# Reordering of the steady-state step on the Pool, Activation, Vector and Tensor queues, with paired layer-norm statistics and a split SiLU gate

A Trainium2 kernel in raw Bass, reviewed for correctness before it was run.

## The reference

~~~python
import numpy as np
import jax
import jax.numpy as jnp
def _softmax(x, axis=-1):
    return jax.nn.softmax(x, axis=axis)
def _gelu(x):
    return jax.nn.gelu(x, approximate=True)
def _silu(x):
    return jax.nn.silu(x)
def _sigmoid(x):
    return jax.nn.sigmoid(x)
def _layernorm(x, axis=-1, eps=1e-05):
    m = jnp.mean(x, axis=axis, keepdims=True)
    v = jnp.var(x, axis=axis, keepdims=True)
    return (x - m) / jnp.sqrt(v + eps)
def _scatter_add(tgt, idx, src, axis=0):
    return tgt.at[idx].add(src)
def _segment_sum(src, seg, n):
    return jax.ops.segment_sum(src, seg, n)
kernel_name = 'mk_sandwich_d1_jaxref_r8_deb0f5'
def setup_inputs(seed: int=0):
    np.random.seed(seed)
    _w = jnp.asarray
    def _L0_attn_setup():
        import jax, jax.numpy as jnp
        import numpy as np
        B, S, H = (4, 512, 128)
        GAMMA = 0.96875
        def decay_mask(seq_len, gamma, dtype=jnp.float32):
            i = jnp.arange(seq_len)[:, None]
            j = jnp.arange(seq_len)[None, :]
            exp = (i - j).astype(dtype)
            return jnp.where(i >= j, jnp.power(jnp.asarray(gamma, dtype), exp), jnp.zeros((), dtype))
        key = jax.random.key(seed)
        ks = jax.random.split(key, 6)
        sc = 1.0 / np.sqrt(H)
        return {'x': jax.random.normal(ks[0], (B, S, H), dtype=jnp.float32), 'Wq': jax.random.normal(ks[1], (H, H), dtype=jnp.float32) * sc, 'bq': jax.random.normal(ks[2], (H,), dtype=jnp.float32) * 0.01, 'Wk': jax.random.normal(ks[3], (H, H), dtype=jnp.float32) * sc, 'bk': jax.random.normal(ks[4], (H,), dtype=jnp.float32) * 0.01, 'Wv': jax.random.normal(ks[5], (H, H), dtype=jnp.float32) * sc}
    _L0_attn_in = _L0_attn_setup()
    def _L0_ffn_setup():
        import jax, jax.numpy as jnp
        import numpy as np
        D_IN, D_HID = (128, 512)
        def _ternary(key, shape):
            return jax.random.randint(key, shape, -1, 2).astype(jnp.float32)
        def _tlin(x, w, s):
            return jnp.einsum('bsi,oi->bso', x, w) * s
        key = jax.random.key(seed)
        ks = jax.random.split(key, 12)
        inv = lambda fan: 1.0 / np.sqrt(fan).astype(np.float32)
        return {'x': jax.random.normal(ks[0], (4, 256, D_IN), dtype=jnp.float32), 'w1_w': _ternary(ks[1], (D_HID, D_IN)), 'w1_s': jax.random.uniform(ks[2], (D_HID,), dtype=jnp.float32) * inv(D_IN), 'w2_w': _ternary(ks[3], (D_HID, D_IN)), 'w2_s': jax.random.uniform(ks[4], (D_HID,), dtype=jnp.float32) * inv(D_IN), 'h1_w': _ternary(ks[5], (D_HID, D_HID)), 'h1_s': jax.random.uniform(ks[6], (D_HID,), dtype=jnp.float32) * inv(D_HID), 'h2_w': _ternary(ks[7], (D_HID, D_HID)), 'h2_s': jax.random.uniform(ks[8], (D_HID,), dtype=jnp.float32) * inv(D_HID), 'w3_w': _ternary(ks[9], (D_IN, D_HID)), 'w3_s': jax.random.uniform(ks[10], (D_IN,), dtype=jnp.float32) * inv(D_HID)}
    _L0_ffn_in = _L0_ffn_setup()
    _d = {'L0_attn_x': _L0_attn_in['x'], 'L0_attn_Wq': _L0_attn_in['Wq'], 'L0_attn_bq': _L0_attn_in['bq'], 'L0_attn_Wk': _L0_attn_in['Wk'], 'L0_attn_bk': _L0_attn_in['bk'], 'L0_attn_Wv': _L0_attn_in['Wv'], 'L0_ffn_w1_w': _L0_ffn_in['w1_w'], 'L0_ffn_w1_s': _L0_ffn_in['w1_s'], 'L0_ffn_w2_w': _L0_ffn_in['w2_w'], 'L0_ffn_w2_s': _L0_ffn_in['w2_s'], 'L0_ffn_h1_w': _L0_ffn_in['h1_w'], 'L0_ffn_h1_s': _L0_ffn_in['h1_s'], 'L0_ffn_h2_w': _L0_ffn_in['h2_w'], 'L0_ffn_h2_s': _L0_ffn_in['h2_s'], 'L0_ffn_w3_w': _L0_ffn_in['w3_w'], 'L0_ffn_w3_s': _L0_ffn_in['w3_s']}
    _x0 = _d['L0_attn_x']
    _d['L0_attn_x'] = jax.random.normal(jax.random.fold_in(jax.random.key(seed), 1), (8, 1024, 128), dtype=_x0.dtype)
    del _x0
    return _d
def reference(L0_attn_x, L0_attn_Wq, L0_attn_bq, L0_attn_Wk, L0_attn_bk, L0_attn_Wv, L0_ffn_w1_w, L0_ffn_w1_s, L0_ffn_w2_w, L0_ffn_w2_s, L0_ffn_h1_w, L0_ffn_h1_s, L0_ffn_h2_w, L0_ffn_h2_s, L0_ffn_w3_w, L0_ffn_w3_s):
    def _L0_attn_ref(x, Wq, bq, Wk, bk, Wv):
        import jax, jax.numpy as jnp
        import numpy as np
        B, S, H = (4, 512, 128)
        GAMMA = 0.96875
        def decay_mask(seq_len, gamma, dtype=jnp.float32):
            i = jnp.arange(seq_len)[:, None]
            j = jnp.arange(seq_len)[None, :]
            exp = (i - j).astype(dtype)
            return jnp.where(i >= j, jnp.power(jnp.asarray(gamma, dtype), exp), jnp.zeros((), dtype))
        seq_len = x.shape[1]
        q = jnp.einsum('bsh,oh->bso', x, Wq) + bq
        k = jnp.einsum('bsh,oh->bso', x, Wk) + bk
        v = jnp.einsum('bsh,oh->bso', x, Wv)
        D = decay_mask(seq_len, GAMMA, x.dtype)
        scores = jnp.einsum('bqh,bkh->bqk', q, k) * D[None]
        return jnp.einsum('bqk,bkh->bqh', scores, v)
    def _L0_ffn_ref(x, w1_w, w1_s, w2_w, w2_s, h1_w, h1_s, h2_w, h2_s, w3_w, w3_s):
        import jax, jax.numpy as jnp
        import numpy as np
        D_IN, D_HID = (128, 512)
        def _ternary(key, shape):
            return jax.random.randint(key, shape, -1, 2).astype(jnp.float32)
        def _tlin(x, w, s):
            return jnp.einsum('bsi,oi->bso', x, w) * s
        h = jax.nn.silu(_tlin(x, w1_w, w1_s)) * _tlin(x, w2_w, w2_s)
        h = jax.nn.gelu(_tlin(h, h1_w, h1_s), approximate=False)
        h = jax.nn.gelu(_tlin(h, h2_w, h2_s), approximate=False)
        return _tlin(h, w3_w, w3_s)
    x = L0_attn_x
    x = x + _layernorm(_L0_attn_ref(_layernorm(x, axis=-1), L0_attn_Wq, L0_attn_bq, L0_attn_Wk, L0_attn_bk, L0_attn_Wv), axis=-1)
    x = x + _layernorm(_L0_ffn_ref(_layernorm(x, axis=-1), L0_ffn_w1_w, L0_ffn_w1_s, L0_ffn_w2_w, L0_ffn_w2_s, L0_ffn_h1_w, L0_ffn_h1_s, L0_ffn_h2_w, L0_ffn_h2_s, L0_ffn_w3_w, L0_ffn_w3_s), axis=-1)
    return x
_drawn_inputs = setup_inputs
def setup_inputs(seed=0):
    import zlib
    import numpy as np
    out = dict(_drawn_inputs(seed))
    spreads = {}
    factors = {'L0_attn_bq': 6.818, 'L0_attn_bk': 8.0}
    for name, (base, spread) in spreads.items():
        noise = np.random.default_rng([zlib.crc32(name.encode()), seed]).standard_normal(out[name].shape)
        drawn = base * np.exp(spread * noise) if base else spread * noise
        out[name] = jnp.asarray(drawn.astype(out[name].dtype))
    for name, factor in factors.items():
        out[name] = (out[name] * factor).astype(out[name].dtype)
    return out
~~~

## The kernel before

This version passed the check below.

Parts that the change does not touch are left out, as marked.

~~~python
from contextlib import ExitStack
import numpy as np
import concourse.bass as bass
from concourse import mybir
F32 = mybir.dt.float32
F32R = mybir.dt.float32r
I32 = mybir.dt.int32
ALU = mybir.AluOpType
ACT = mybir.ActivationFunctionType
P = 128
EPS = 1e-5
GAMMA = 0.96875
CHUNKS = 4
TOK = CHUNKS * P
C_IDENT, C_TRI, C_GS, C_IGS2, C_EPS2 = 0, P, 2 * P, 2 * P + 1, 2 * P + 2
C_COLS = 2 * P + 3
A_Q, A_K, A_V, A_BQ, A_BK = 0, P, 2 * P, 3 * P, 3 * P + 1
A_COLS = 3 * P + 2
def decay_tables():
    j = np.arange(P, dtype=np.float64)
    gs = GAMMA ** ((P - 1 - j) / 2)
    table = np.zeros((P, C_COLS), np.float64)
# ... lines 23 to 28 left out
def sandwich(nc, x_dram, table_dram, attn_w_dram, ffn_w_dram, scales_dram, out_dram, hidden):
    K = hidden // P
    TILES = x_dram.shape[0] // TOK
# ... lines 32 to 36 left out
    W_COLS = W_3 + K * P
    S_1, S_2, S_H1, S_H2, S_3 = 0, K, 2 * K, 3 * K, 4 * K
    S_COLS = 4 * K + 1
    PIECES = [(W_1, W_H1), (W_H1, W_H2), (W_H2, W_3), (W_3, W_COLS)]
    x_tiles = x_dram.rearrange("(t c p) h -> t p c h", c=CHUNKS, p=P)
    out_tiles = out_dram.rearrange("(t c p) h -> t p c h", c=CHUNKS, p=P)
    with ExitStack() as ctx:
        def sb(name, shape, dt=F32):
            return ctx.enter_context(nc.sbuf_tensor(name, shape, dt))
        def sem(name):
            return ctx.enter_context(nc.semaphore(name))
        def bank(name):
            return ctx.enter_context(nc.psum_tensor(name, [P, TOK], F32))
# ... lines 50 to 141 left out
        LAST = (TILES // 2 - 1, 1)
# ... lines 143 to 145 left out
        def wait(eng, semaphore, value):
            if not isinstance(value, int) or value > 0:
                eng.wait_ge(semaphore, value)
        def by_itself(eng, turns):
            eng.sem_inc(turns, 1)
        def steps(run_body, fori):
# ... lines 152 to 157 left out
            run_body((TILES // 2 - 1, 1), attend=False, gated=False)
        def chunk(c):
            return slice(c * P, (c + 1) * P)
        def flat(t):
            return t[:].rearrange("p c h -> p (c h)")
        POOL_PIECES, DVE_PIECES = (2, 3), (0, 1)
# ... lines 164 to 169 left out
        def _(sp):
            def load(tile, q):
                wait(sp, x1_done, count((q - 1, tile)))
                sp.dma_start(x_in[tile][:], x_tiles[q * 2 + tile]).then_inc(x_loaded[tile], 16)
            def store(b, q):
                wait(sp, result_done, count((q, b)))
# ... lines 176 to 194 left out
        def _(pool):
            def inverse_root(tile, i):
                wait(pool, ln_stats[i], count(tile, 3))
                nc.gpsimd.tensor_tensor(rstd[:, i, :], var_eps[:, i, :], neg_half[:], ALU.pow).then_inc(ln_rstd[i], 1)
            def round_hi(out, in_, done):
                by_itself(pool, pool_turns)
                nc.gpsimd.tensor_scalar(out, in_, 1.0, 1.0, ALU.mult, ALU.mult).then_inc(done, 1)
            def xs_rounded(tile):
                wait(pool, xs_done, count(tile))
# ... lines 204 to 213 left out
            def silu_rounded(tile, m):
                wait(pool, silu_done, count(tile, K, m + 1))
                wait(pool, h1_ps, count(before(tile), K))
                round_hi(ha_hi[:, m, :], h_a[m % 2][:], ha_hi_done)
            def gelu_low(tile, m, layer):
                hi, lo, hi_done, lo_done = ((hb_hi, hb_lo, hb_hi_done, hb_lo_done) if layer == 1
                                            else (hc_hi, hc_lo, hc_hi_done, hc_lo_done))
                wait(pool, hi_done, count(tile, K, m + 1))
                nc.gpsimd.tensor_tensor(lo[:, m, :], h_g[m % 2][:], hi[:, m, :].bitcast(F32), ALU.subtract).then_inc(lo_done, 1)
            def residual1(tile):
                b = tile[1]
                wait(pool, attn_n_done, count(tile))
                wait(pool, x1_late_done, count((tile[0] - 1, b)))
                nc.gpsimd.tensor_tensor(x1[b][:], attn_n[:], x_in[b][:], ALU.add).then_inc(x1_done, 1)
            def keep_x1(tile):
                wait(pool, result_done, count(before(tile)))
                by_itself(pool, pool_turns)
                nc.gpsimd.tensor_scalar(flat(x1_late), flat(x1[tile[1]]), 1.0, 1.0, ALU.mult, ALU.mult).then_inc(x1_late_done, 1)
            def residual2(tile):
                q, b = tile
                wait(pool, ffn_n_done, count(tile))
                wait(pool, x1_late_done, count(tile))
                if not isinstance(q, int) or q > 0:
                    wait(pool, stored[b], q * 16)
                nc.gpsimd.tensor_tensor(result[b][:], ffn_n[:], x1_late[:], ALU.add).then_inc(result_done, 1)
            def body(tile, attend=True, gated=True):
                ahead2, ahead1 = (tile[0] + 1, tile[1]), after(tile)
                finish = not (isinstance(tile[0], int) and tile == (0, 0))
                if finish and gated:
                    inverse_root(ahead1, 1)
                if attend:
                    inverse_root(ahead2, 0)
                gelu_low(tile, 0, 1)
                if attend:
                    xs_rounded(ahead2)
                if finish and gated:
                    residual1(ahead1)
                gelu_low(tile, 1, 1)
                gelu_low(tile, 2, 1)
                if gated:
                    inverse_root(ahead1, 2)
                if finish:
                    inverse_root(before(tile), 3)
                if attend:
                    state_rounded(ahead2)
                if finish:
                    residual2(before(tile))
                keep_x1(tile)
                if attend:
                    scores_rounded(ahead2)
                gelu_low(tile, 0, 2)
                if gated:
                    silu_rounded(ahead1, 0)
                    silu_rounded(ahead1, 1)
                gelu_low(tile, 1, 2)
                if gated:
                    silu_rounded(ahead1, 2)
                    silu_rounded(ahead1, 3)
                gelu_low(tile, 2, 2)
            pool.wait_ge(dve_setup, 1)
            t0, t1 = (0, 0), (0, 1)
            inverse_root(t0, 0)
            xs_rounded(t0)
            inverse_root(t1, 0)
            state_rounded(t0)
            scores_rounded(t0)
            xs_rounded(t1)
            inverse_root(t0, 1)
            state_rounded(t1)
            residual1(t0)
            scores_rounded(t1)
            inverse_root(t0, 2)
            for i in POOL_PIECES:
                split_low(pool, nc.gpsimd, i)
# ... lines 288 to 296 left out
        def _(act):
            def xsT_rounded(tile, banks=ps_att):
                wait(act, xsT_done, count(tile))
                wait(act, scores_ps, count(before(tile)))
                nc.scalar.activation(xsT_hi[:], banks[0][:], ACT.Copy).then_inc(xsT_hi_done, 1)
            def y_rounded(tile, banks=ps_att):
                wait(act, y_ps, count(tile))
                wait(act, r_ps, count(before(tile)))
                nc.scalar.activation(y_hi[:], banks[0][:], ACT.Copy).then_inc(y_hi_done, 1)
            def r_rounded(tile, banks=ps_att):
                wait(act, r_ps, count(tile))
                wait(act, attn_ps, count(before(tile)))
                nc.scalar.activation(r_hi[:], banks[0][:], ACT.Copy).then_inc(r_hi_done, 1)
            def x2T_rounded(tile):
                wait(act, x2T_ps, count(tile))
                wait(act, z_ps, count(before(tile), K))
                nc.scalar.activation(x2T_hi[:], ps_att[0][:], ACT.Copy).then_inc(x2T_hi_done, 1)
            def normalise(i, source, out, done):
                for c in range(CHUNKS):
                    last = nc.scalar.activation(out[:, c, :], source[:, chunk(c)], ACT.Identity,
                                                bias=neg_mr[:, i, c:c + 1], scale=rstd[:, i, c:c + 1])
                last.then_inc(done, 1)
            def attn_normed(tile, banks=ps_att):
                wait(act, ln_bias[1], count(tile))
                wait(act, x1_done, count(before(tile)))
                normalise(1, banks[1], attn_n, attn_n_done)
            def ffn_scaled(tile):
                wait(act, w3_ps, count(tile))
                wait(act, ffn_ps, count(before(tile)))
                nc.scalar.activation(ffnT[:], ps_z[0][1][:], ACT.Identity, scale=scales[:, S_3:S_3 + 1]).then_inc(ffnT_done, 1)
            def ffn_normed(tile):
                wait(act, ln_bias[3], count(tile))
                wait(act, result_done, count(before(tile)))
                normalise(3, ps_z[0][0], ffn_n, ffn_n_done)
            def tanh_half(tile, m):
                wait(act, z_ps, count(tile, K, m + 1))
                wait(act, gate_done, count(tile, K, m - 1))
                nc.scalar.activation(tanh_z[m % 2][:], ps_z[m % 2][0][:], ACT.Tanh,
                                     scale=half_s1[:, m:m + 1]).then_inc(tanh_done, 1)
            def gelu(tile, m, layer):
                if layer == 1:
                    ps_ready, freed = h1_ps, (1, tile) if m >= 2 else (2, before(tile))
                    readers, out, s, done, hi_done = (h2_ps, count(before(tile), K)), hb_hi, S_H1, gelu1_done, hb_hi_done
                else:
                    ps_ready, freed = h2_ps, (2, tile) if m >= 2 else (1, tile)
                    readers, out, s, done, hi_done = (w3_ps, count(before(tile))), hc_hi, S_H2, gelu2_done, hc_hi_done
                s_m = scales[:, s + m:s + m + 1]
                wait(act, ps_ready, count(tile, K, m + 1))
                wait(act, *low_done(*freed, (m - 2) % K))
                nc.scalar.activation(h_g[m % 2][:], ps_h[m % 2][:], ACT.Gelu, scale=s_m).then_inc(done, 1)
                wait(act, *readers)
                nc.scalar.activation(out[:, m, :], ps_h[m % 2][:], ACT.Gelu, scale=s_m).then_inc(hi_done, 1)
            def body(tile, attend=True, gated=True):
                ahead2, ahead1 = (tile[0] + 1, tile[1]), after(tile)
                finish = not (isinstance(tile[0], int) and tile == (0, 0))
                gelu(tile, 0, 1)
                if finish:
                    ffn_scaled(before(tile))
                if finish and gated:
                    attn_normed(ahead1)
                gelu(tile, 1, 1)
                gelu(tile, 2, 1)
                if attend:
                    xsT_rounded(ahead2)
                gelu(tile, 3, 1)
                if attend:
                    y_rounded(ahead2)
                if finish:
                    ffn_normed(before(tile))
                gelu(tile, 0, 2)
                if gated:
                    x2T_rounded(ahead1)
                gelu(tile, 1, 2)
                if gated:
                    tanh_half(ahead1, 0)
                    tanh_half(ahead1, 1)
                if attend:
                    r_rounded(ahead2)
                gelu(tile, 2, 2)
                if gated:
                    tanh_half(ahead1, 2)
                    tanh_half(ahead1, 3)
                gelu(tile, 3, 2)
            def w_rounded(i):
                lo, hi = PIECES[i]
                act.wait_ge(w_in[i], 16)
                nc.scalar.activation(w_hi[:, lo:hi], w_raw[:, lo:hi], ACT.Copy).then_inc(w_hi_done, 1)
            act.dma_start(table[:], table_dram).then_inc(table_in, 16)
            act.dma_start(scales[:], scales_dram).then_inc(scales_in, 16)
            act.wait_ge(dve_setup, 2)
            nc.scalar.activation(warm[:], ones[:], ACT.Gelu).then_inc(act_setup, 1)
            t0, t1 = (0, 0), (0, 1)
            xsT_rounded(t0)
            y_rounded(t0)
# ... lines 391 to 403 left out
                act.wait_ge(act_setup, i + 2)
                nc.scalar.activation(w_abs[:, 0:hi - lo], w_lo[:, lo:hi].bitcast(F32), ACT.Abs,
                                     accum_out=lo_sums[:, i:i + 1]).then_inc(act_setup, 1)
            x2T_rounded(t0)
            attn_normed(t1, ps_h)
            act.wait_ge(act_setup, 2)
            for m in range(K):
                tanh_half((0, 0), m)
            steps(body, act.Fori)
            last = (TILES // 2 - 1, 1)
            ffn_scaled(last)
            ffn_normed(last)
        @block.vector
        def _(dve):
            sub, mult, add = ALU.subtract, ALU.mult, ALU.add
            def layer_stats(tile, i, source):
                for c in range(CHUNKS):
                    last = nc.vector.bn_stats(stats[:, i, c, :], source(c))
                last.then_inc(ln_stats[i], 1)
                dve.wait_ge(ln_stats[i], count(tile, 3, 1))
                by_itself(dve, dve_turns)
                for c in range(CHUNKS):
                    last = nc.vector.bn_aggr(mean_var[:, i, c, :], stats[:, i, c, :])
                last.then_inc(ln_stats[i], 1)
                dve.wait_ge(ln_stats[i], count(tile, 3, 2))
                eps = table[:, C_EPS2:C_EPS2 + 1] if i == 1 else eps_col[:]
                factor = table[:, C_IGS2:C_IGS2 + 1] if i == 0 else ones[:]
                nc.vector.tensor_scalar(var_eps[:, i, :], mean_var[:, i, :, 1], eps, factor, add, mult).then_inc(ln_stats[i], 1)
            def norm_bias(tile, i):
                wait(dve, ln_rstd[i], count(tile))
                nc.vector.scalar_tensor_tensor(neg_mr[:, i, :], mean_var[:, i, :, 0], -1.0, rstd[:, i, :], mult, mult).then_inc(ln_bias[i], 1)
            def lo_part(out, full, hi, done):
                nc.vector.tensor_tensor(out, full, hi.bitcast(F32), sub).then_inc(done, 1)
            def x_stats(tile):
                q, b = tile
                wait(dve, x_loaded[b], (q + 1) * 16)
                layer_stats(tile, 0, lambda c: x_in[b][:, c, :])
            def xs_normed(tile):
                b = tile[1]
                wait(dve, ln_rstd[0], count(tile))
                wait(dve, xs_hi_done, count(before(tile)))
                wait(dve, xs_lo_done, count(before(tile)))
                wait(dve, xsT_done, count(before(tile)))
                for c in range(CHUNKS):
                    last = nc.vector.tensor_scalar(xs[:, c, 0:P - 1], x_in[b][:, c, 0:P - 1], mean_var[:, 0, c, 0:1],
                                                   rstd[:, 0, c:c + 1], sub, mult)
                last.then_inc(xs_done, 1)
            def xs_low(tile):
                wait(dve, xs_hi_done, count(tile))
                lo_part(flat(xs_lo), flat(xs), flat(xs_hi), xs_lo_done)
            def xsT_low(tile, banks=ps_att):
                wait(dve, xsT_hi_done, count(tile))
                lo_part(xsT_lo[:], banks[0][:], xsT_hi[:], xsT_lo_done)
            def state_chain(tile, banks=ps_att):
                b = tile[1]
                wait(dve, outer_ps, count(tile))
                wait(dve, state_hi_done, count(before(tile)))
                wait(dve, state_lo_done, count(before(tile)))
                for c in range(CHUNKS):
                    if c < CHUNKS - 1:
                        out = state[b][:, c + 1, :]
                    else:
                        out = state[1][:, 0, :] if b == 0 else sink[:]
                    wait(dve, state_done, count(tile, CHUNKS, c))
                    nc.vector.scalar_tensor_tensor(out, state[b][:, c, :], G128, banks[1][:, chunk(c)], mult, add).then_inc(state_done, 1)
            def state_low(tile):
                wait(dve, state_hi_done, count(tile))
                wait(dve, r_ps, count(before(tile)))
                lo_part(flat(state_lo), flat(state[tile[1]]), flat(state_hi), state_lo_done)
            def y_low(tile, banks=ps_att):
                wait(dve, y_hi_done, count(tile))
                lo_part(y_lo[:], banks[0][:], y_hi[:], y_lo_done)
            def scores_masked(tile, banks=ps_att):
                wait(dve, scores_ps, count(tile))
                wait(dve, scores_hi_done, count(before(tile)))
                wait(dve, scores_lo_done, count(before(tile)))
                tri = table[:, None, C_TRI:C_TRI + P].to_broadcast([P, CHUNKS, P])
                nc.vector.tensor_tensor(scores[:].rearrange("p (c i) -> p c i", c=CHUNKS),
                                        banks[1][:].rearrange("p (c i) -> p c i", c=CHUNKS), tri, mult).then_inc(scores_done, 1)
            def scores_low(tile):
                wait(dve, scores_hi_done, count(tile))
                wait(dve, r_ps, count(before(tile)))
                lo_part(scores_lo[:], scores[:], scores_hi[:], scores_lo_done)
            def r_low(tile, banks=ps_att):
                wait(dve, r_hi_done, count(tile))
                lo_part(r_lo[:], banks[0][:], r_hi[:], r_lo_done)
            def attn_stats(tile, banks=ps_att):
                wait(dve, attn_ps, count(tile))
                layer_stats(tile, 1, lambda c: banks[1][:, chunk(c)])
            def x1_stats(tile):
                wait(dve, x1_done, count(tile))
                layer_stats(tile, 2, lambda c: x1[tile[1]][:, c, :])
            def x2_normed(tile):
                wait(dve, ln_rstd[2], count(tile))
                wait(dve, x2T_ps, count(before(tile)))
                for c in range(CHUNKS):
                    last = nc.vector.tensor_scalar(x2[:, c, :], x1[tile[1]][:, c, :], mean_var[:, 2, c, 0:1],
                                                   rstd[:, 2, c:c + 1], sub, mult)
                last.then_inc(x2_done, 1)
            def x2T_low(tile):
                wait(dve, x2T_hi_done, count(tile))
                lo_part(x2T_lo[:], ps_att[0][:], x2T_hi[:], x2T_lo_done)
            def silu_gate(tile, m):
                wait(dve, tanh_done, count(tile, K, m + 1))
                wait(dve, silu_done, count(tile, K, m - 1))
                nc.vector.scalar_tensor_tensor(gate[m % 2][:], tanh_z[m % 2][:], 1.0, ps_z[m % 2][0][:], add, mult).then_inc(gate_done, 1)
                wait(dve, gate_done, count(tile, K, m + 1))
                wait(dve, ha_hi_done, count(tile, K, m - 1))
                wait(dve, ha_lo_done, count(tile, K, m - 1))
                nc.vector.scalar_tensor_tensor(h_a[m % 2][:], gate[m % 2][:], silu_s[:, m:m + 1], ps_z[m % 2][1][:], mult, mult).then_inc(silu_done, 1)
            def ha_low(tile, m):
                wait(dve, ha_hi_done, count(tile, K, m + 1))
                lo_part(ha_lo[:, m, :], h_a[m % 2][:], ha_hi[:, m, :], ha_lo_done)
            def gelu_low(tile, m, layer):
                hi, lo, hi_done, lo_done = ((hb_hi, hb_lo, hb_hi_done, hb_lo_last) if layer == 1
                                            else (hc_hi, hc_lo, hc_hi_done, hc_lo_last))
                wait(dve, hi_done, count(tile, K, m + 1))
                lo_part(lo[:, m, :], h_g[m % 2][:], hi[:, m, :], lo_done)
            def ffn_stats(tile):
                wait(dve, ffn_ps, count(tile))
                layer_stats(tile, 3, lambda c: ps_z[0][0][:, chunk(c)])
            def body(tile, attend=True, gated=True):
                ahead2, ahead1 = (tile[0] + 1, tile[1]), after(tile)
                finish = not (isinstance(tile[0], int) and tile == (0, 0))
                if finish and gated:
                    attn_stats(ahead1)
                if attend:
                    x_stats(ahead2)
                if finish and gated:
                    norm_bias(ahead1, 1)
                if attend:
                    xs_normed(ahead2)
                    xs_low(ahead2)
                if gated:
                    x1_stats(ahead1)
                if attend:
                    xsT_low(ahead2)
                if finish:
                    ffn_stats(before(tile))
                gelu_low(tile, 3, 1)
                if attend:
                    y_low(ahead2)
                if finish:
                    norm_bias(before(tile), 3)
                if attend:
                    state_chain(ahead2)
                if gated:
                    x2_normed(ahead1)
                if attend:
                    state_low(ahead2)
                    scores_masked(ahead2)
                if gated:
                    x2T_low(ahead1)
                if attend:
                    scores_low(ahead2)
                if gated:
                    silu_gate(ahead1, 0)
                    silu_gate(ahead1, 1)
                    ha_low(ahead1, 0)
                    ha_low(ahead1, 1)
                if attend:
                    r_low(ahead2)
                if gated:
                    silu_gate(ahead1, 2)
                    silu_gate(ahead1, 3)
                    ha_low(ahead1, 2)
                    ha_low(ahead1, 3)
                gelu_low(tile, 3, 2)
            nc.vector.memset(neg_half[:], -0.5).then_inc(dve_setup, 1)
            nc.vector.memset(ones[:], 1.0).then_inc(dve_setup, 1)
            nc.vector.memset(eps_col[:], EPS).then_inc(dve_setup, 1)
            nc.vector.memset(state[0][:, 0, :], 0.0).then_inc(dve_setup, 1)
            dve.wait_ge(attn_in, 16)
            for w, col, bias in ((wq_aug, A_Q, A_BQ), (wk_aug, A_K, A_BK)):
                nc.vector.tensor_copy(w[:, P - 1:P], attn_w[:, bias:bias + 1]).then_inc(dve_setup, 1)
                nc.vector.tensor_scalar(w[:, 0:P - 1], attn_w[:, col:col + P - 1], attn_w[:, col + P - 1:col + P],
                                        None, sub).then_inc(dve_setup, 1)
            nc.vector.tensor_scalar(wv_aug[:], attn_w[:, A_V:A_V + P], attn_w[:, A_V + P - 1:A_V + P],
                                    None, sub).then_inc(dve_setup, 1)
            dve.wait_ge(table_in, 16)
            for c in range(CHUNKS):
                nc.vector.tensor_copy(xs[:, c, P - 1:P], table[:, C_GS:C_GS + 1]).then_inc(dve_setup, 1)
            x_stats((0, 0))
            dve.wait_ge(dve_setup, 9 + CHUNKS)
            dve.wait_ge(pe_setup, 2)
            nc.vector.tensor_copy(a_hi[:], ps_z[1][0][:, 0:P]).then_inc(dve_setup, 1)
            nc.vector.tensor_copy(v_hi[:], ps_z[1][1][:, 0:P]).then_inc(dve_setup, 1)
            dve.wait_ge(dve_setup, 11 + CHUNKS)
            nc.vector.tensor_tensor(a_lo[:], ps_z[1][0][:, 0:P], a_hi[:].bitcast(F32), sub).then_inc(dve_setup, 1)
            nc.vector.tensor_tensor(v_lo[:], ps_z[1][1][:, 0:P], v_hi[:].bitcast(F32), sub).then_inc(dve_setup, 1)
            t0, t1 = (0, 0), (0, 1)
            xs_normed(t0)
            x_stats(t1)
            xs_low(t0)
            xsT_low(t0)
            state_chain(t0)
            y_low(t0)
            xs_normed(t1)
            state_low(t0)
            scores_masked(t0)
            scores_low(t0)
            split_low(dve, nc.vector, DVE_PIECES[0])
            r_low(t0)
            xs_low(t1)
            xsT_low(t1, ps_h)
            attn_stats(t0)
            state_chain(t1, ps_h)
            norm_bias(t0, 1)
            y_low(t1, ps_h)
            state_low(t1)
            split_low(dve, nc.vector, DVE_PIECES[1])
            x1_stats(t0)
            scores_masked(t1, ps_h)
            scores_low(t1)
            x2_normed(t0)
            r_low(t1, ps_h)
            x2T_low(t0)
            attn_stats(t1, ps_h)
            norm_bias(t1, 1)
            dve.wait_ge(act_setup, len(PIECES) + 2)
            nc.vector.reduce_sum(lo_sum[:], lo_sums[:], axis=mybir.AxisListType.X).then_inc(dve_setup, 1)
            nc.vector.tensor_tensor(silu_s[:], half_s1[:], scales[:, S_2:S_2 + K], mult).then_inc(dve_setup, 1)
            dve.wait_ge(pe_setup, 3)
            nc.vector.tensor_copy(flag[0:1, :], ps_z[1][0][0:1, 0:1]).then_inc(dve_setup, 1)
            dve.wait_ge(dve_setup, 15 + CHUNKS)
            for m in range(K):
                silu_gate((0, 0), m)
                ha_low((0, 0), m)
            steps(body, dve.Fori)
            last = (TILES // 2 - 1, 1)
            ffn_stats(last)
            norm_bias(last, 3)
        @block.tensor
        def _(pe):
            def product(out, left, right, start, stop, exact=False):
                terms = [(0, 0), (0, 1)] if exact else [(0, 0), (0, 1), (1, 0)]
                for n, (i, j) in enumerate(terms):
                    last = nc.tensor.matmul(out, left[i], right[j], start=start and n == 0,
                                            stop=stop and n == len(terms) - 1)
                return last
            def cut(pair, *index):
                return [t[index] for t in pair]
            every = slice(None)
            def transpose4(out, source):
                for c in range(CHUNKS):
                    last = nc.tensor.transpose(out[:, chunk(c)], source(c), table[:, C_IDENT:C_IDENT + P])
                return last
            def xs_transposed(tile, banks=ps_att):
                wait(pe, xs_done, count(tile))
                if banks is ps_att:
                    wait(pe, r_lo_done, count(before(tile)))
                transpose4(banks[0], lambda c: xs[:, c, :]).then_inc(xsT_done, 1)
            def outer_products(tile, banks=ps_att):
                wait(pe, xs_lo_done, count(tile))
                if banks is ps_att:
                    wait(pe, attn_n_done, count(before(tile)))
                for c in range(CHUNKS):
                    x_c = cut((xs_hi, xs_lo), every, c, every)
                    last = product(banks[1][:, chunk(c)], x_c, x_c, True, True)
                last.then_inc(outer_ps, 1)
            def queries(tile, banks=ps_att):
                wait(pe, xsT_lo_done, count(tile))
                product(banks[0][:], [a_hi[:], a_lo[:]], [xsT_hi[:], xsT_lo[:]], True, True).then_inc(y_ps, 1)
            def score_blocks(tile, banks=ps_att):
                wait(pe, y_lo_done, count(tile))
                wait(pe, state_done, count(tile, CHUNKS))
# ... lines 670 to 672 left out
                last.then_inc(scores_ps, 1)
            def retained(tile, banks=ps_att):
                wait(pe, scores_lo_done, count(tile))
                wait(pe, state_lo_done, count(tile))
# ... lines 677 to 684 left out
                last.then_inc(r_ps, 1)
            def values(tile, banks=ps_att):
                wait(pe, r_lo_done, count(tile))
                for c in range(CHUNKS):
                    last = product(banks[1][:, chunk(c)], cut((r_hi, r_lo), every, chunk(c)), [v_hi[:], v_lo[:]], True, True)
                last.then_inc(attn_ps, 1)
            def x2_transposed(tile, behind=True):
                wait(pe, x2_done, count(tile))
                wait(pe, *((y_lo_done, count(after(tile))) if behind else (r_lo_done, count(tile))))
                transpose4(ps_att[0], lambda c: x2[:, c, :]).then_inc(x2T_ps, 1)
            def weight(column, m, k=0):
                at = column + k * hidden + m * P
                return [w_hi[:, at:at + P], w_lo[:, at:at + P]]
            def ffn_parts(exact):
                def gated_layer(tile, m):
# ... lines 700 to 705 left out
                    last.then_inc(z_ps, 1)
                def hidden_layer(tile, m, layer):
                    if layer == 1:
                        parts, column, done = (ha_hi, ha_lo), W_H1, h1_ps
                        freed = (hb_hi_done, tile) if m >= 2 else (hc_hi_done, before(tile))
                    else:
                        parts, column, done = (hb_hi, hb_lo), W_H2, h2_ps
                        freed = (hc_hi_done, tile) if m >= 2 else (hb_hi_done, tile)
                    if layer == 1 and m < 2 and isinstance(tile[0], int) and tile == (0, 0):
                        wait(pe, *[(r_lo_done, 2), (attn_n_done, 2)][m])
                    wait(pe, freed[0], count(freed[1], K, (m - 2) % K + 1))
                    for k in range(K):
                        if m == 0:
                            wait(pe, *((ha_lo_done, count(tile, K, k + 1)) if layer == 1 else low_done(1, tile, k)))
                        last = product(ps_h[m % 2][:], weight(column, m, k), cut(parts, every, k, every), k == 0, k == K - 1, exact)
                    last.then_inc(done, 1)
                def last_layer(tile):
                    wait(pe, silu_done, count(after(tile), K, 3) if tile is not LAST else TILES * K)
                    for k in range(K):
                        wait(pe, *low_done(2, tile, k))
                        at = W_3 + k * P
                        last = product(ps_z[0][1][:], [w_hi[:, at:at + P], w_lo[:, at:at + P]],
                                       cut((hc_hi, hc_lo), every, k, every), k == 0, k == K - 1, exact)
                    last.then_inc(w3_ps, 1)
                def ffn_transposed(tile):
                    wait(pe, ffnT_done, count(tile))
                    transpose4(ps_z[0][0], lambda c: ffnT[:, chunk(c)]).then_inc(ffn_ps, 1)
                def body(tile, attend=True, gated=True):
                    ahead2, ahead1 = (tile[0] + 1, tile[1]), after(tile)
                    finish = not (isinstance(tile[0], int) and tile == (0, 0))
                    hidden_layer(tile, 0, 1)
                    if finish:
                        last_layer(before(tile))
                    hidden_layer(tile, 1, 1)
                    hidden_layer(tile, 2, 1)
                    if finish:
                        ffn_transposed(before(tile))
                    if attend:
                        xs_transposed(ahead2)
                    hidden_layer(tile, 3, 1)
                    if attend:
                        queries(ahead2)
                        outer_products(ahead2)
                    hidden_layer(tile, 0, 2)
                    if attend:
                        score_blocks(ahead2)
                    if gated:
                        x2_transposed(ahead1, behind=attend)
                    hidden_layer(tile, 1, 2)
                    if gated:
                        gated_layer(ahead1, 0)
                        gated_layer(ahead1, 1)
                    if attend:
                        retained(ahead2)
                    hidden_layer(tile, 2, 2)
                    if gated:
                        gated_layer(ahead1, 2)
                        gated_layer(ahead1, 3)
                    if attend:
                        values(ahead2)
                    hidden_layer(tile, 3, 2)
                for m in range(K):
                    gated_layer((0, 0), m)
                steps(body, pe.Fori)
                last_layer(LAST)
                ffn_transposed(LAST)
            pe.wait_ge(dve_setup, 9)
            pe.wait_ge(table_in, 16)
            nc.tensor.matmul(ps_z[1][0][:, 0:P], wq_aug[:], wk_aug[:], start=True, stop=True).then_inc(pe_setup, 1)
            nc.tensor.transpose(ps_z[1][1][:, 0:P], wv_aug[:], table[:, C_IDENT:C_IDENT + P]).then_inc(pe_setup, 1)
            t0, t1 = (0, 0), (0, 1)
            xs_transposed(t0)
# ... lines 778 to 786 left out
            score_blocks(t1, ps_h)
            x2_transposed(t0, behind=False)
            retained(t1, ps_h)
            values(t1, ps_h)
            pe.wait_ge(dve_setup, 14 + CHUNKS)
            nc.tensor.matmul(ps_z[1][0][0:1, 0:1], lo_sum[:], ones[:], start=True, stop=True).then_inc(pe_setup, 1)
            pe.wait_ge(dve_setup, 16 + CHUNKS)
            any_lo = pe.value_load(flag[0:1, 0:1].bitcast(I32))
# ... lines 795 to 798 left out
def kernel(**inputs):
# ... lines 800 to 818 left out
    args = [nc.dram_tensor(n, v.shape, F32, kind="ExternalInput").ap() for n, v in arrays.items()]
    out = nc.dram_tensor("out_0", (batch * seq, d), F32, kind="ExternalOutput").ap()
# ... lines 821 to 824 left out
~~~

## The change

The change shortens stalls in the software-pipelined body by moving independent steps between a producer and its consumer on four engines. On the Vector engine two layer-norm statistics now share one `layer_stats` call, so the stages of one norm fill the completion wait of the other. The SiLU step is split into `silu_gate` and `silu_times`, so two gates run before their multiplies. The Tensor, Activation and Pool orders are shifted to match, with hidden-layer and GELU work placed ahead of attention steps that would wait.

~~~diff
--- before.py
+++ after.py
@@ -255,22 +255,22 @@
                 if finish:
                     inverse_root(before(tile), 3)
                 if attend:
                     state_rounded(ahead2)
+                gelu_low(tile, 0, 2)
                 if finish:
                     residual2(before(tile))
                 keep_x1(tile)
                 if attend:
                     scores_rounded(ahead2)
-                gelu_low(tile, 0, 2)
+                gelu_low(tile, 1, 2)
                 if gated:
                     silu_rounded(ahead1, 0)
                     silu_rounded(ahead1, 1)
-                gelu_low(tile, 1, 2)
+                gelu_low(tile, 2, 2)
                 if gated:
                     silu_rounded(ahead1, 2)
                     silu_rounded(ahead1, 3)
-                gelu_low(tile, 2, 2)
             pool.wait_ge(dve_setup, 1)
             t0, t1 = (0, 0), (0, 1)
             inverse_root(t0, 0)
             xs_rounded(t0)
@@ -354,26 +354,25 @@
                     ffn_scaled(before(tile))
                 if finish and gated:
                     attn_normed(ahead1)
                 gelu(tile, 1, 1)
+                if attend:
+                    xsT_rounded(ahead2)
                 gelu(tile, 2, 1)
-                if attend:
-                    xsT_rounded(ahead2)
                 gelu(tile, 3, 1)
                 if attend:
                     y_rounded(ahead2)
                 if finish:
                     ffn_normed(before(tile))
                 gelu(tile, 0, 2)
+                gelu(tile, 1, 2)
                 if gated:
                     x2T_rounded(ahead1)
-                gelu(tile, 1, 2)
-                if gated:
                     tanh_half(ahead1, 0)
                     tanh_half(ahead1, 1)
+                gelu(tile, 2, 2)
                 if attend:
                     r_rounded(ahead2)
-                gelu(tile, 2, 2)
                 if gated:
                     tanh_half(ahead1, 2)
                     tanh_half(ahead1, 3)
                 gelu(tile, 3, 2)
@@ -415,30 +414,35 @@
             ffn_normed(last)
         @block.vector
         def _(dve):
             sub, mult, add = ALU.subtract, ALU.mult, ALU.add
-            def layer_stats(tile, i, source):
-                for c in range(CHUNKS):
-                    last = nc.vector.bn_stats(stats[:, i, c, :], source(c))
-                last.then_inc(ln_stats[i], 1)
-                dve.wait_ge(ln_stats[i], count(tile, 3, 1))
-                by_itself(dve, dve_turns)
-                for c in range(CHUNKS):
-                    last = nc.vector.bn_aggr(mean_var[:, i, c, :], stats[:, i, c, :])
-                last.then_inc(ln_stats[i], 1)
-                dve.wait_ge(ln_stats[i], count(tile, 3, 2))
-                eps = table[:, C_EPS2:C_EPS2 + 1] if i == 1 else eps_col[:]
-                factor = table[:, C_IGS2:C_IGS2 + 1] if i == 0 else ones[:]
-                nc.vector.tensor_scalar(var_eps[:, i, :], mean_var[:, i, :, 1], eps, factor, add, mult).then_inc(ln_stats[i], 1)
+            def layer_stats(*norms):
+                for tile, i, source in norms:
+                    for c in range(CHUNKS):
+                        last = nc.vector.bn_stats(stats[:, i, c, :], source(c))
+                    last.then_inc(ln_stats[i], 1)
+                for tile, i, _ in norms:
+                    dve.wait_ge(ln_stats[i], count(tile, 3, 1))
+                    by_itself(dve, dve_turns)
+                    for c in range(CHUNKS):
+                        last = nc.vector.bn_aggr(mean_var[:, i, c, :], stats[:, i, c, :])
+                    last.then_inc(ln_stats[i], 1)
+                for tile, i, _ in norms:
+                    dve.wait_ge(ln_stats[i], count(tile, 3, 2))
+                    eps = table[:, C_EPS2:C_EPS2 + 1] if i == 1 else eps_col[:]
+                    factor = table[:, C_IGS2:C_IGS2 + 1] if i == 0 else ones[:]
+                    nc.vector.tensor_scalar(var_eps[:, i, :], mean_var[:, i, :, 1], eps, factor, add, mult).then_inc(ln_stats[i], 1)
             def norm_bias(tile, i):
                 wait(dve, ln_rstd[i], count(tile))
                 nc.vector.scalar_tensor_tensor(neg_mr[:, i, :], mean_var[:, i, :, 0], -1.0, rstd[:, i, :], mult, mult).then_inc(ln_bias[i], 1)
             def lo_part(out, full, hi, done):
                 nc.vector.tensor_tensor(out, full, hi.bitcast(F32), sub).then_inc(done, 1)
-            def x_stats(tile):
+            def x_norm(tile):
                 q, b = tile
                 wait(dve, x_loaded[b], (q + 1) * 16)
-                layer_stats(tile, 0, lambda c: x_in[b][:, c, :])
+                return tile, 0, lambda c: x_in[b][:, c, :]
+            def x_stats(tile):
+                layer_stats(x_norm(tile))
             def xs_normed(tile):
                 b = tile[1]
                 wait(dve, ln_rstd[0], count(tile))
                 wait(dve, xs_hi_done, count(before(tile)))
@@ -486,14 +490,18 @@
                 lo_part(scores_lo[:], scores[:], scores_hi[:], scores_lo_done)
             def r_low(tile, banks=ps_att):
                 wait(dve, r_hi_done, count(tile))
                 lo_part(r_lo[:], banks[0][:], r_hi[:], r_lo_done)
+            def attn_norm(tile, banks=ps_att):
+                wait(dve, attn_ps, count(tile))
+                return tile, 1, lambda c: banks[1][:, chunk(c)]
             def attn_stats(tile, banks=ps_att):
-                wait(dve, attn_ps, count(tile))
-                layer_stats(tile, 1, lambda c: banks[1][:, chunk(c)])
+                layer_stats(attn_norm(tile, banks))
+            def x1_norm(tile):
+                wait(dve, x1_done, count(tile))
+                return tile, 2, lambda c: x1[tile[1]][:, c, :]
             def x1_stats(tile):
-                wait(dve, x1_done, count(tile))
-                layer_stats(tile, 2, lambda c: x1[tile[1]][:, c, :])
+                layer_stats(x1_norm(tile))
             def x2_normed(tile):
                 wait(dve, ln_rstd[2], count(tile))
                 wait(dve, x2T_ps, count(before(tile)))
                 for c in range(CHUNKS):
@@ -506,8 +514,9 @@
             def silu_gate(tile, m):
                 wait(dve, tanh_done, count(tile, K, m + 1))
                 wait(dve, silu_done, count(tile, K, m - 1))
                 nc.vector.scalar_tensor_tensor(gate[m % 2][:], tanh_z[m % 2][:], 1.0, ps_z[m % 2][0][:], add, mult).then_inc(gate_done, 1)
+            def silu_times(tile, m):
                 wait(dve, gate_done, count(tile, K, m + 1))
                 wait(dve, ha_hi_done, count(tile, K, m - 1))
                 wait(dve, ha_lo_done, count(tile, K, m - 1))
                 nc.vector.scalar_tensor_tensor(h_a[m % 2][:], gate[m % 2][:], silu_s[:, m:m + 1], ps_z[m % 2][1][:], mult, mult).then_inc(silu_done, 1)
@@ -518,55 +527,65 @@
                 hi, lo, hi_done, lo_done = ((hb_hi, hb_lo, hb_hi_done, hb_lo_last) if layer == 1
                                             else (hc_hi, hc_lo, hc_hi_done, hc_lo_last))
                 wait(dve, hi_done, count(tile, K, m + 1))
                 lo_part(lo[:, m, :], h_g[m % 2][:], hi[:, m, :], lo_done)
+            def ffn_norm(tile):
+                wait(dve, ffn_ps, count(tile))
+                return tile, 3, lambda c: ps_z[0][0][:, chunk(c)]
             def ffn_stats(tile):
-                wait(dve, ffn_ps, count(tile))
-                layer_stats(tile, 3, lambda c: ps_z[0][0][:, chunk(c)])
+                layer_stats(ffn_norm(tile))
             def body(tile, attend=True, gated=True):
                 ahead2, ahead1 = (tile[0] + 1, tile[1]), after(tile)
                 finish = not (isinstance(tile[0], int) and tile == (0, 0))
-                if finish and gated:
+                if not finish:
+                    x_stats(ahead2)
+                elif attend:
+                    layer_stats(attn_norm(ahead1), x_norm(ahead2))
+                elif gated:
                     attn_stats(ahead1)
-                if attend:
-                    x_stats(ahead2)
                 if finish and gated:
                     norm_bias(ahead1, 1)
                 if attend:
                     xs_normed(ahead2)
                     xs_low(ahead2)
-                if gated:
+                    xsT_low(ahead2)
+                if not finish:
                     x1_stats(ahead1)
-                if attend:
-                    xsT_low(ahead2)
-                if finish:
+                elif gated:
+                    layer_stats(x1_norm(ahead1), ffn_norm(before(tile)))
+                else:
                     ffn_stats(before(tile))
                 gelu_low(tile, 3, 1)
                 if attend:
                     y_low(ahead2)
+                    state_chain(ahead2)
                 if finish:
                     norm_bias(before(tile), 3)
-                if attend:
-                    state_chain(ahead2)
                 if gated:
                     x2_normed(ahead1)
                 if attend:
                     state_low(ahead2)
+                if gated:
+                    x2T_low(ahead1)
+                if attend:
                     scores_masked(ahead2)
                 if gated:
-                    x2T_low(ahead1)
+                    silu_gate(ahead1, 0)
                 if attend:
                     scores_low(ahead2)
                 if gated:
-                    silu_gate(ahead1, 0)
                     silu_gate(ahead1, 1)
+                    silu_times(ahead1, 0)
+                    silu_times(ahead1, 1)
                     ha_low(ahead1, 0)
                     ha_low(ahead1, 1)
                 if attend:
                     r_low(ahead2)
                 if gated:
                     silu_gate(ahead1, 2)
                     silu_gate(ahead1, 3)
+                    silu_times(ahead1, 2)
+                    silu_times(ahead1, 3)
                     ha_low(ahead1, 2)
                     ha_low(ahead1, 3)
                 gelu_low(tile, 3, 2)
             nc.vector.memset(neg_half[:], -0.5).then_inc(dve_setup, 1)
@@ -627,8 +646,9 @@
             nc.vector.tensor_copy(flag[0:1, :], ps_z[1][0][0:1, 0:1]).then_inc(dve_setup, 1)
             dve.wait_ge(dve_setup, 15 + CHUNKS)
             for m in range(K):
                 silu_gate((0, 0), m)
+                silu_times((0, 0), m)
                 ha_low((0, 0), m)
             steps(body, dve.Fori)
             last = (TILES // 2 - 1, 1)
             ffn_stats(last)
@@ -746,19 +766,19 @@
                     if attend:
                         queries(ahead2)
                         outer_products(ahead2)
                     hidden_layer(tile, 0, 2)
+                    hidden_layer(tile, 1, 2)
+                    if gated:
+                        x2_transposed(ahead1, behind=attend)
                     if attend:
                         score_blocks(ahead2)
                     if gated:
-                        x2_transposed(ahead1, behind=attend)
-                    hidden_layer(tile, 1, 2)
-                    if gated:
                         gated_layer(ahead1, 0)
                         gated_layer(ahead1, 1)
+                    hidden_layer(tile, 2, 2)
                     if attend:
                         retained(ahead2)
-                    hidden_layer(tile, 2, 2)
                     if gated:
                         gated_layer(ahead1, 2)
                         gated_layer(ahead1, 3)
                     if attend:
~~~

## The check

The check is the build for the chip, then a run in the instruction-level simulator with its race detector on. The run must end, and the outputs must be finite and agree with the reference within bounds. The ways it can end:

A. it passes
B. a data race: two accesses to the same memory (SBUF, PSUM or DRAM) that nothing orders, a PSUM bank conflict among them
C. a semaphore race: a wait that different increments can meet, or an increment or clear that is not ordered with a wait and can change what the wait sees
D. deadlock or hang: instructions wait on each other for ever, whether the build finds the cycle, the simulator stops, or the run times out
E. NaN or inf turns up in an output or on the way
F. wrong values: finite, but they differ from the reference by more than the check allows
G. a read of memory that was never written or still holds another tile's data, or an access out of bounds
H. the build refuses the kernel: no space, an operand or instruction that the hardware rules do not allow, or a check of the builder such as low-precision accumulation
I. the chip stops the program with an error

## The review, before the run

Arithmetic, shapes and dtypes are untouched; only order changes. The main risks are a cycle between the four in-order queues, then a buffer whose protection came from the old order. Below, t is the current tile, t+1 is `ahead1` and t+2 is `ahead2`.

**Deadlock, first half of a trip.**
- Vector now runs `xsT_low(ahead2)` before the x1 and ffn statistics. It needs ACT `xsT_rounded`, which now follows `gelu(tile, 1, 1)`.
- That needs PE `xs_transposed`, behind `hidden_layer(tile, 2, 1)` (needs `hb_hi_done` 1) and `ffn_transposed` (needs `ffn_scaled`). Both ACT producers come earlier, and `xs_done` comes from Vector's preceding step.
- The paired `x1_norm(ahead1), ffn_norm(before(tile))` needs Pool `residual1` and PE `ffn_transposed`. Neither depends on later Vector work.
- In the attention/x pair, the attention statistics now also wait for `x_loaded`. The load waits for `x1_done` of tile t, produced before trip t. Vector already waited for this load before `norm_bias(ahead1, 1)`.

**Deadlock, second half.**
- Pool `gelu_low(tile, 0, 2)` now precedes `residual2`. It needs ACT `gelu(tile, 0, 2)`, behind `ffn_normed(before(tile))`. That needs `inverse_root(before(tile), 3)`, still earlier on Pool.
- `x2_transposed` needs `x2_normed` and `y_low`, both on Vector before `x2T_low`. ACT `x2T_rounded` follows `gelu(tile, 1, 2)`, whose product PE now issues before `x2_transposed`.
- `score_blocks` needs only `y_lo_done` and `state_done`, so `scores_masked` after `x2T_low` closes.
- `silu_gate(ahead1, 0)` ahead of `scores_low` needs `tanh_half` 0, hence `gated_layer` 0. PE issues that before `retained`, the consumer of `scores_lo`.
- `r_rounded` after `gelu(tile, 2, 2)` matches PE issuing `hidden_layer(tile, 2, 2)` before `retained`.

**SiLU split.** `gate` and `h_a` have two slots.
- Gates 0 and 1 wait for `silu_done` at base-1 and base+0. Gates 2 and 3 wait for base+1 and base+2, so multiplies 0 and 1 have finished with the slots.
- Each multiply waits for its own `gate_done`. Multiplies 2 and 3 still wait for `ha_hi_done` and `ha_lo_done` at base+1 and base+2.
- `last_layer` waits for silu count 3, which still means gate 2 and multiply 2 have left `ps_z[0]`.

**PSUM.**
- `ps_att[0]` carries xsT, y, x2T, r. The guards are `r_lo_done`, `xsT_lo_done`, `y_lo_done`, then `x2T_low`. The last precedes `scores_low`, whose `scores_lo_done` `retained` awaits.
- `ps_att[1]` carries outer, scores, attention, guarded by `attn_n_done`, `state_done` and the chain through `r_lo_done`.
- `ffn_normed` still precedes `x2T_rounded` on ACT, ahead of the next gated writes to `ps_z[0]`.

**Statistics.** Each norm keeps its own `ln_stats[i]` with three increments and index-separated `stats`, `mean_var` and `var_eps`. Every same-engine read still follows a wait at count 1 or 2, and `by_itself` still precedes each `bn_aggr` group. `rstd[:, 1]` is reused only after `attn_n_done`, through `outer_products`, `values` and `attn_ps`.

**GELU slots.** `h_g` reuse is guarded by explicit `low_done` waits: layer-2 m=2 needs Pool low 0, m=3 needs low 1. Both stay ahead of any Pool wait on those steps.

**Peeled trips.** Tile (0,0) takes `x_stats` and `x1_stats` alone. With `attend=False`, attention statistics run alone and x1/ffn stay paired; with `gated=False`, only `ffn_stats` remains. The initial loop calls gate, multiply and low part in order. Increment totals are unchanged.

**Least trusted place.** The waits of `gated_layer` are not shown. If item 1 waited for multiply 0, the new `silu_gate(ahead1, 1)` before `silu_times(ahead1, 0)` would deadlock. Two `ps_z` pairs call for the m-1 count used by `tanh_half` and `silu_gate`, and with that count it closes.

Chances: A 88%, B 3%, C 1%, D 5%, E 0.5%, F 1%, G 0.5%, H 1%, I 0%.

Forecast: A

## The result

The version passed the check.

## Which parts matter

Each of these was run through the same check:

- the change without its part at lines 259 to 268 (from `if finish:`) of the kernel before: deadlocked ("DeadlockException: Deadlock detected! / simulate(): machine quiescent with 46 timeline(s) still parked — deadlock: /   core 0 I-1450: parked on SemWait { wait: SyncWait { sync_type: semaphore, id: 130, ant_name: Some("xs_hi_done"), wait_mode: sem_ge_imm, wait_value: Some(4), wait_reg: None }, receive_overhead_ns: 7 }")
- the change without its part at lines 522 to 541 (from `def ffn_stats(tile):`) of the kernel before: was refused by the build ("ValueError: not enough values to unpack (expected 3, got 2) /   line 153, in steps: run_body((0, 1)) /   line 551, in body: ffn_stats(before(tile))")

## Why

The new order holds because no moved step, by the printed waits, needs work that is queued behind it on any of the four in-order queues. The pass covers the lines not printed as well, as far as they ran with these inputs.

**SiLU split.** `gate` and `h_a` have two slots each. `silu_gate` item 2 waits `wait(dve, silu_done, count(tile, K, m - 1))`, so multiply 0 must have released slot 0, and `silu_times(ahead1, 0)` precedes that gate on Vector. Items 0 and 1 ask for no multiply of the same tile, so two gates may run first. Grouping three gates before any multiply would park item 2 on a multiply behind it on the same queue (not run). The remaining doubt was whether `gated_layer` item 1 waits for multiply 0. Its waits are not printed, but such a wait would close a cycle, so the pass rules it out.

**Paired statistics.** The pair uses separate `ln_stats[i]`, `stats[:, i, ...]` and `mean_var[:, i, ...]`. Each stage after the first waits for its own norm: `count(tile, 3, 1)`, then `count(tile, 3, 2)`. Calls must match the new signature. The run that left out the part from `def ffn_stats(tile):` shows this: "not enough values to unpack (expected 3, got 2)". This fits the old call `layer_stats(tile, 3, ...)`, whose first argument, a two-element tile, is unpacked as a norm. That refusal says nothing about ordering.

**Early `xsT_low`.** It now precedes the x1 and ffn statistics. ACT supplies it from `xsT_rounded(ahead2)` after `gelu(tile, 1, 1)`, and PE's `xs_transposed(ahead2)` comes after `ffn_transposed(before(tile))`. Neither needs a later Vector step of that trip.

**Pool's low parts.** Here a left-out run gives evidence. The named range, 259 to 268, ends before the old last line of the Pool body, `gelu_low(tile, 2, 2)`, which the change deletes. If that deletion stayed while the range was restored, `body` has no such call at all. The report fits this:

- In trip (0, 1), ACT begins with `gelu(tile, 0, 1)`. Its `freed` is `(2, before(tile))`, so it waits for the layer-2 low part `(0 - 2) % K` = 2 of tile (0, 0), with K = 4. No Pool step in trip (0, 0) would supply it.
- In the same trip, Pool places `gelu_low(tile, 0, 1)` before `xs_rounded(ahead2)`. Pool therefore waits for ACT's `hb_hi_done`.
- Vector places `xs_low(ahead2)` after `xs_normed(ahead2)`, whose `rstd` Pool supplies earlier. It waits for `xs_hi_done` of tile (1, 1), the fourth tile: "wait_value: Some(4)".

So Vector waits for Pool, Pool for ACT, and ACT for a Pool step that is absent. The passing version keeps all three calls per trip. `gelu_low(tile, 2, 2)` follows `silu_rounded(ahead1, 1)`. ACT's matching `gelu(tile, 2, 2)` needs Pool's low 0, which is earlier still.

**Not settled.** Only one of 46 parked timelines is printed, `low_done` and `count` are not printed, and `xs_rounded` is printed only in part. The complete old Pool order beside the other new orders was not run. That run would show whether the Pool reordering is needed or only its call count matters. Nothing shown tells whether the change is faster.

## On a chip

The check counts a PSUM bank conflict that nothing orders as a data race and reported none, but the real timing of engines on shared banks was not run. The Trainium skill's PSUM page says that two engines on one bank and quadrant at once raise an error, even at disjoint columns, so on a chip freedom from that error rests on the semaphore chains between ACT, Vector and PE readers and writers. No chip run is shown.

## The review in hindsight

The forecast was right. The deciding step was following each moved step to its producer's position on the other queues, above all "`silu_gate(ahead1, 0)` ahead of `scores_low` needs `tanh_half` 0, hence `gated_layer` 0", together with the slot counts for the split SiLU. It also named one wait it could not read, that of `gated_layer`, and stated what would follow if it were different.

One real gap is under "GELU slots", where only layer-2 items 2 and 3 are traced. A cross-trip wait is skipped: `gelu(tile, 0, 1)` has `freed` of `(2, before(tile))`, so it needs the previous tile's layer-2 low part 2. That is the call the change moved off the end of the Pool body, and its absence best fits the deadlock of the left-out run. In the version reviewed the call is still there, so the conclusion was unaffected.

"Increment totals are unchanged" was correct, but no count was written out. Listing Pool's three `gelu_low(tile, m, 2)` calls would have shown it for that step.

## What to carry to other kernels

When steps are reordered on in-order queues, count that each producer call still occurs once per trip, then follow waits that reach back to the previous trip as well as those inside it. A call lost in a move can surface as a park on a different semaphore on another engine. When a helper's signature changes, check every caller: one old-style call was enough for the build to refuse the kernel.
